# A change to a kernel

A Trainium2 kernel in raw Bass. Each change is traced through the code before it is run; then its result is given, and at the end why.

## The inputs

From the reference program:

~~~python
kernel_name = 'mk_adaln_ffn_d1_seqx_r8_1b29ed'
~~~

The reference program's inputs, by name, type and shape:

~~~text
x: float32 [128, 32, 128]
condB_tauraws: float32 [128]
cond_256: float32 [128, 32]
condB_bn2: float32 [128]
cond_1024: float32 [128, 128]
L0_cond_tau_ctx: float32 []
L0_cond_Wg: float32 [128, 256]
L0_cond_bg: float32 [128]
L0_cond_Wn1: float32 [32, 128]
L0_cond_bn1: float32 [32]
L0_cond_Wsoma: float32 [128, 128]
L0_cond_bsoma: float32 [128]
L0_cond_Wtemp: float32 [128, 128]
L0_cond_btemp: float32 [128]
L0_cond_Wout: float32 [128, 128]
L0_cond_gamma: float32 [128]
L0_cond_beta: float32 [128]
L0_ffn_w_router: float32 [128]
L0_ffn_W1: float32 [128, 512]
L0_ffn_b1: float32 [512]
L0_ffn_W2: float32 [512, 128]
L0_ffn_b2: float32 [128]
~~~

## The kernel

This version passes the check below. Parts that the changes do not touch are left out, as marked.

~~~python
from contextlib import ExitStack
import concourse.bass as bass
from concourse import mybir
P = 128
B, T, E, D, F, HN = 128, 32, 128, 128, 512, 32
# ... lines 6 to 19 stand in the diff
NF = F // P
BANK = 512
SLOT = 2 * BANK
NSLOT = 4
OW = E + 2
NP = 3
# ... lines 26 to 28 left out
F32 = mybir.dt.float32
F32R = mybir.dt.float32r
# ... lines 31 to 50 stand in the diff
    out, n = [], 0
    for i, step in enumerate(a):
        out.append(step)
        while n < len(b) and start + (end - start) * (n + 0.5) / len(b) <= (i + 1) / len(a):
# ... lines 55 to 68 stand in the diff
RING = [(s, i) for s in STEPS if s[0] in READERS for i in range(2 if s[0] == "state" else 1)]
USE = {u: n for n, u in enumerate(RING)}
def filled(step, i=0):
    return USE[step, i] // NSLOT + 1
def reads_before(step, i=0):
    n = USE[step, i]
# ... lines 75 to 80 stand in the diff
        def sb(name, shape, dt=F32):
            return ctx.enter_context(nc.sbuf_tensor(name, shape, dt))
# ... lines 83 to 85 left out
        ident = sb("ident", [P, P])
        ones = sb("ones", [P, P])
# ... lines 88 to 94 left out
        w1_sb = sb("w1_sb", [P, F])
        w2_sb = sb("w2_sb", [P, NF, E])
        turned_w = sb("turned_w", [P, 3 * P + HN])
        wgx_t, wgc_t, wsoma_t = (turned_w[:, i * P:(i + 1) * P] for i in range(3))
        wn1_t = turned_w[:, 3 * P:3 * P + HN]
        wn2_t = sb("wn2_t", [HN, D])
        wtemp_t = sb("wtemp_t", [P, E])
        wout_t = sb("wout_t", [P, OW])
        bg, bsoma, btemp = sb("bg", [P, 1]), sb("bsoma", [P, 1]), sb("btemp", [P, 1])
        bn1, bn2 = sb("bn1", [HN, 1]), sb("bn2", [P, 1])
        gamma_c, beta_c, router = sb("gamma_c", [P, 1]), sb("beta_c", [P, 1]), sb("router", [P, 1])
        b1_c = sb("b1_c", [P, NF])
        gamma_r, beta_r, b2_r = sb("gamma_r", [P, E]), sb("beta_r", [P, E]), sb("b2_r", [P, E])
# ... lines 108 to 113 stand in the diff
        blend_w = sb("blend_w", [P, E])
        decayed_hi, decayed_lo = sb("decayed_hi", [P, L, E], F32R), sb("decayed_lo", [P, L, E], F32R)
        powers = sb("powers", [P, L + 1])
        tail_row = sb("tail_row", [P, BT, T])
        tail = sb("tail", [P, D])
        rw = sb("rw", [P, 2])
# ... lines 120 to 130 stand in the diff
        state = sb("state", [P, BT, QT, E])
        carried = sb("carried", [P, 2, BR, L])
        prod = sb("prod", [P, NP, SLOT])
        prod_res = sb("prod_res", [P, NT, E])
        o_sb = sb("o_sb", [P, 2, NT, OW])
        stats = sb("stats", [P, NT, 6])
        small = sb("small", [P, 10, NT])
        score = sb("score", [P, T])
        score_b = sb("score_b", [P, T])
        compared = sb("compared", [P, 2, T, T], BF16)
        gt, eq = compared[:, 0], compared[:, 1]
        ctx_decay = compared[:, :, :, :].rearrange("p i t u -> p (i t u)").bitcast(F32)
        rank_b = sb("rank_b", [P, T])
        rank_n = sb("rank_n", [P, T])
        weight = sb("weight", [P, NT])
        pick = sb("pick", [P, NT, SEL])
        pick_t = sb("pick_t", [P, NS, P])
        hid_t = sb("hid_t", [P, NSEL])
        down = sb("down", [P, NS, E])
        h1 = o_sb[0:HN].rearrange("p i n w -> p i (n w)")[:, :, 0:COLS]
        decayed = state[:, :, :, :].rearrange("p b n e -> p (b n) e")
        x_in = [sem(f"x_in{r}") for r in range(R)]
        wa_in, ba_in, tau_in, wb_in, rest_in = (sem(n) for n in ("wa_in", "ba_in", "tau_in", "wb_in", "rest_in"))
        own_pool, own_dve = sem("own_pool"), sem("own_dve")
# ... lines 155 to 161 left out
        gated_done, split_done = sem("gated_done"), sem("split_done")
        hi_done = sem("hi_done")
        acc_done = sem("acc_done")
        sg_done = sem("sg_done")
        var_done, std_done = sem("var_done"), sem("std_done")
        norm_done = sem("norm_done")
        score_done, sig_done = sem("score_done"), sem("sig_done")
# ... lines 169 to 195 stand in the diff
            return r * L + i
# ... lines 197 to 211 stand in the diff
                         allow_slow_non_contiguous=True).then_inc(rest_in, 16)
            sp.dma_start(gamma_r[:, :], row(gamma)).then_inc(rest_in, 16)
            sp.dma_start(beta_r[:, :], row(beta)).then_inc(rest_in, 16)
            sp.dma_start(b2_r[:, :], row(b_2)).then_inc(rest_in, 16)
# ... lines 216 to 222 stand in the diff
            nc.gpsimd.memset(ident[:, :], 0.0).then_inc(own_pool, 1)
            nc.gpsimd.memset(ones[:, :], 1.0).then_inc(own_pool, 1)
# ... lines 225 to 240 left out
            for step in STEPS:
# ... lines 242 to 279 stand in the diff
                             (btemp[:, :], col(b_temp)), (gamma_c[:, :], col(gamma)), (beta_c[:, :], col(beta)),
                             (router[:, :], col(w_router))):
                act.dma_start(dst, src).then_inc(wb_in, 16)
            for step in STEPS:
# ... lines 284 to 290 stand in the diff
                    act.wait_ge(alphas_done, 2)
                    nc.scalar.activation(sexp[:, :], blend_t[:, :], ACT.Exp, bias=smax[:, :],
                                         accum_out=ssum[:, :]).then_inc(exped, 1)
                    act.wait_ge(ba_in, 4 * 16)
# ... lines 295 to 323 stand in the diff
                elif kind == "carry":
                    if r >= 2 and k == 0:
                        act.wait_ge(acc_done, sums_to(r - 1, 0))
# ... lines 327 to 336 stand in the diff
                        act.wait_ge(res_done, r - 1)
                        act.wait_ge(full(last), filled(last))
                    src = slot(step).rearrange("p (h n) -> p h n", h=2)[:, :, 0:2 * OW]
# ... lines 340 to 367 stand in the diff
            own = [0]
            def settled():
                own[0] += 1
                return own[0]
# ... lines 372 to 375 left out
            for step in STEPS:
                kind, r, k = step
                if kind in ("turn_a", "turn_b", "turn_c", "turn_d", "nat", "unit", "down", "scatter"):
                    dve.wait_ge(full(step), filled(step))
# ... lines 380 to 385 stand in the diff
                    nc.vector.reciprocal(alphas[:, :], tau_s[:, :]).then_inc(own_dve, 1)
                    dve.wait_ge(own_dve, settled())
# ... lines 388 to 398 left out
                elif kind == "alpha":
# ... lines 400 to 412 left out
                    nc.vector.tensor_tensor(rw[:, 0:1], gamma_c[:, :], router[:, :], ALU.mult)
                    nc.vector.tensor_tensor(rw[:, 1:2], beta_c[:, :], router[:, :], ALU.mult).then_inc(tabled, 1)
# ... lines 415 to 427 stand in the diff
                                            ALU.subtract).then_inc(tabled, 1)
                elif kind == "turn_d":
                    nc.vector.tensor_copy(wout_t[:, E:E + 2], slot(step)[:, 0:2]).then_inc(read(step), 1)
                    nc.vector.tensor_copy(rsum[:, :], slot(step)[:, 2:4]).then_inc(read(step), 1)
# ... lines 432 to 442 stand in the diff
                    if r >= 2:
                        last = ("unit", r - 2, LAGS[-1])
# ... lines 445 to 465 stand in the diff
                        nc.vector.tensor_tensor(
                            state[:, 2 * i:2 * i + 2].rearrange("p b n e -> p (b n) e"),
                            slot(step, i).rearrange("p (n e) -> p n e", e=E),
                            blend_w[:, None, :].to_broadcast([P, 2 * QT, E]), ALU.mult).then_inc(read(step, i), 1)
                elif kind == "unit":
                    dve.wait_ge(gated_done, r + 1)
                    if k:
                        n = r * (L - 1) + LAGS.index(k) - 1
# ... lines 474 to 487 stand in the diff
                    for n in range(k * QT, (k + 1) * QT):
                        last = nc.vector.bn_stats(stats[:, n, :], o_sb[:, r % 2, n, 0:E])
# ... lines 490 to 497 stand in the diff
                    dve.wait_ge(own_dve, settled())
                    nc.vector.tensor_tensor(s[2], s[1], s[1], ALU.mult).then_inc(own_dve, 1)
                    dve.wait_ge(own_dve, settled())
                    nc.vector.scalar_tensor_tensor(out=s[4], in0=s[2], scalar=E / 4.0, in1=s[3],
                                                   op0=ALU.mult, op1=ALU.add).then_inc(own_dve, 1)
                    dve.wait_ge(own_dve, settled())
# ... lines 504 to 519 stand in the diff
                    nc.vector.transpose(score_b[:, :], score[:, :]).then_inc(own_dve, 1)
                    dve.wait_ge(own_dve, settled())
# ... lines 522 to 526 left out
                elif kind == "rank":
# ... lines 528 to 533 left out
                    nc.vector.tensor_reduce(rank_b[:, :], gt[:, :, :], AX_X, ALU.add).then_inc(own_dve, 1)
                    dve.wait_ge(own_dve, settled())
# ... lines 536 to 561 stand in the diff
            for step in STEPS:
# ... lines 563 to 565 left out
                for i in range(2 if kind == "state" else 1):
# ... lines 567 to 573 stand in the diff
                    for i, w in enumerate((wg_in[:, 0:E], wg_in[:, E:2 * E], wsoma_in[:, :])):
# ... lines 575 to 586 left out
                elif kind == "turn_d":
                    pe.wait_ge(tabled, 2)
                    nc.tensor.matmul(dst[:, 0:2], wout_in[:, :], rw[:, :], start=True, stop=True)
# ... lines 590 to 608 stand in the diff
                        last = nc.tensor.matmul(dst[:, half], wn2_t[:, :], h1[:, r % 2, half], start=True, stop=True)
# ... lines 610 to 622 stand in the diff
                            rows = slice(b * T, b * T + L)
                            to = slot(step, b // 2)[:, b % 2 * BANK + n * E:][:, 0:E]
# ... lines 625 to 629 left out
                elif kind == "carry":
                    for i in range(2):
                        pe.wait_ge(read(("state", r, k), i), reads_after(("state", r, k), i))
                    for n in range(QT):
                        for b in range(BT):
                            i = n * BT + b
                            last = nc.tensor.matmul(dst[:, i * L:(i + 1) * L], state[:, b, n, :],
                                                    powers[:, 1:L + 1], start=True, stop=True)
# ... lines 638 to 688 stand in the diff
                                                start=True, stop=True)
                last.then_inc(full(step), 1)
# ... lines 691 to 712 left out
~~~

## The check

Each version is built for the chip and then run in the instruction-level simulator with its race detector on. The run must end, and the outputs must be finite and agree with the reference within bounds. A version can fail by a data race, a semaphore race, a deadlock, NaN or inf, wrong values, a read of memory that it has not written, or a refusal by the build. The simulator fills memory that was never written with NaN and refuses most reads of bytes that still belong to an earlier tile.

## Change 1, to the kernel above

~~~diff
--- before.py
+++ after.py
@@ -6,14 +6,17 @@
 TOPK = T // 2
 L = T // 2
 NCH = T // L
-R = 4
-BR = B // R
-COLS = BR * T
 BT = P // T
-NT = COLS // P
 QT = 4
-NQ = NT // QT
 BQ = BT * QT
+QUADS = (1, 2, 2, 2, 1)
+BEFORE = tuple(sum(QUADS[:r]) for r in range(len(QUADS) + 1))
+R = len(QUADS)
+assert BEFORE[R] * BQ == B
+NQ = max(QUADS)
+NT = NQ * QT
+COLS = NT * P
+BR = NQ * BQ
 SEL = BT * TOPK
 NSEL = NT * SEL
 NS = NSEL // P
@@ -31,20 +34,29 @@
 BF16 = mybir.dt.bfloat16
 REST = 6 * 16
 WB = 7 * 16
-def stage_a(r0, r1):
-    both = (r0, r1)
-    return ([("xt", r, 0) for r in both] + [("context", r, 0) for r in both]
-            + [(kind, r, 0) for r in both for kind in ("soma", "h1")]
-            + [(kind, r, 0) for r in both for kind in ("wg", "mod")])
+def tiles(r):
+    return QUADS[r] * QT
+def per_quad(kind, r):
+    return [(kind, r, k) for k in range(QUADS[r])]
+def stage_a(r):
+    return [("xt", r, 0), ("context", r, 0), ("soma", r, 0), ("h1", r, 0), ("wg", r, 0), ("mod", r, 0)]
 def unit(r, *lags):
     return [("unit", r, lag) for lag in lags]
 def stage_b(r):
-    return ([("split", r, 0), ("nat", r, 0)] + unit(r, 0, 12, 1, 15) + [("state", r, 0)] + unit(r, 2, 13)
-            + [("nat", r, 1)] + unit(r, 3, 14) + [("carry", r, 0)] + unit(r, 4, 11) + [("state", r, 1)]
-            + unit(r, 5, 10, 6) + [("carry", r, 1)] + unit(r, 9, 7, 8) + [("sum", r, 0)])
+    last = QUADS[r] - 1
+    steps = [("split", r, 0), ("nat", r, 0)] + unit(r, 0, 12, 1, 15) + [("state", r, 0)] + unit(r, 2, 13)
+    if last:
+        steps += [("nat", r, 1)]
+    steps += unit(r, 3, 14) + [("carry", r, 0)] + unit(r, 4, 11)
+    if last:
+        steps += [("state", r, 1)]
+    steps += unit(r, 5, 10, 6)
+    if last:
+        steps += [("carry", r, 1)]
+    return steps + unit(r, 9, 7, 8) + [("sum", r, 0)]
 def stage_c1(r):
-    return [("gate", r, 0), ("out", r, 0), ("out", r, 1), ("var", r, 0), ("score", r, 0), ("rank", r, 0),
-            ("normed", r, 0), ("rank", r, 1), ("pick", r, 0)]
+    return ([("gate", r, 0)] + per_quad("out", r) + [("var", r, 0), ("score", r, 0), ("rank", r, 0),
+            ("normed", r, 0), ("rank", r, 1), ("pick", r, 0), ("residual", r, 0)])
 def stage_c2(r):
     return [("gather", r, 0), ("up", r, 0), ("up", r, 1), ("down", r, 0), ("scatter", r, 0)]
 def merged(a, b, start=0.0, end=1.0):
@@ -55,14 +67,16 @@
             out.append(b[n])
             n += 1
     return out + b[n:]
-FIRST = stage_a(0, 1)
-STEPS = ([("turn_a", 0, 0)] + FIRST[:2] + [("turn_b", 0, 0)] + FIRST[2:5] + [("alpha", 0, 0)] + FIRST[5:]
-         + [("turn_c", 0, 0), ("turn_d", 0, 0)]
-         + merged(stage_b(0), stage_a(2, 3))
-         + merged(stage_b(1), stage_c1(0), 0.2, 1.0)
-         + merged(merged(stage_b(2), stage_c2(0), 0.0, 0.5), stage_c1(1), 0.2, 1.0)
-         + merged(merged(stage_b(3), stage_c2(1), 0.0, 0.5), stage_c1(2), 0.2, 1.0)
-         + merged(stage_c2(2), stage_c1(3), 0.0, 1.0) + stage_c2(3))
+STEPS = ([("turn_a", 0, 0), ("xt", 0, 0), ("decay", 0, 0), ("context", 0, 0), ("soma", 0, 0), ("h1", 0, 0),
+          ("turn_b", 0, 0), ("xt", 1, 0), ("alpha", 0, 0), ("wg", 0, 0), ("turn_c", 0, 0), ("mod", 0, 0),
+          ("tables", 0, 0), ("context", 1, 0), ("turn_d", 0, 0)]
+         + merged(stage_b(0), stage_a(1)[2:] + stage_a(2))
+         + merged(stage_b(1), stage_a(3) + stage_a(4), 0.0, 0.6)
+         + merged(stage_b(2), stage_c1(0) + stage_c1(1), 0.0, 1.0)
+         + merged(stage_b(3), stage_c2(0) + stage_c2(1) + stage_c1(2), 0.0, 1.0)
+         + merged(stage_b(4), stage_c2(2) + stage_c1(3), 0.0, 1.0)
+         + merged(stage_c2(3), stage_c1(4), 0.0, 1.0) + stage_c2(4))
+QUAD = [(r, k) for r in range(R) for k in range(QUADS[r])]
 READERS = {"turn_a": 2, "turn_b": 2, "turn_c": 2, "turn_d": 2, "xt": 1, "soma": 1, "h1": 1, "wg": 1, "mod": 1,
            "nat": 2, "state": 1, "carry": 1, "unit": 1, "gate": 1, "out": 1, "gather": 2, "up": 2, "down": 1,
            "scatter": 1}
@@ -75,6 +89,9 @@
     return sum(READERS[s[0]] for s, _ in RING[n % NSLOT:n:NSLOT])
 def reads_after(step, i=0):
     return reads_before(step, i) + READERS[step[0]]
+H1_LAST = {r % 2: r for kind, r, k in STEPS if kind == "mod"}
+assert all(STEPS.index(("mod", r, 0)) < STEPS.index(("out", p, 0)) for p, r in H1_LAST.items())
+assert max(STEPS.index(("context", r, 0)) for r in range(R)) < STEPS.index(("rank", 0, 0))
 def adaln_ffn(nc, x, tau_raws, w_n2, b_n2, blend, tau_ctx, w_g, b_g, w_n1, b_n1, w_soma, b_soma,
               w_temp, b_temp, w_out, gamma, beta, w_router, w_1, b_1, w_2, b_2, out):
     with ExitStack() as ctx:
@@ -108,6 +125,7 @@
         taus = sb("taus", [P, 2])
         tau_e, tau_s, alphas = sb("tau_e", [P, 2]), sb("tau_s", [P, 2]), sb("alphas", [P, 2])
         alpha, alpha_ctx = alphas[:, 0:1], alphas[:, 1:2]
+        warm = sb("warm", [P, 1])
         smax, ssum, srec = sb("smax", [P, 1]), sb("ssum", [P, 1]), sb("srec", [P, 1])
         sexp = sb("sexp", [P, P])
         blend_t = sb("blend_t", [P, P])
@@ -120,11 +138,11 @@
         rsum = sb("rsum", [P, 2])
         rank_of = sb("rank_of", [P, SEL])
         before = sb("before", [P, T, T], BF16)
-        x_nat = sb("x_nat", [P, R, NT, E])
-        x_t = sb("x_t", [P, R, COLS])
-        ctx_acc = sb("ctx_acc", [P, R, COLS])
-        gm = sb("gm", [P, R, 2, COLS])
-        soma = sb("soma", [P, R, COLS])
+        x_nat = sb("x_nat", [P, B // BT, E])
+        x_t = sb("x_t", [P, B * T])
+        ctx_acc = sb("ctx_acc", [P, B * T])
+        gm = sb("gm", [P, 2 * B * T])
+        soma = sb("soma", [P, B * T])
         mod_hi, mod_lo = sb("mod_hi", [P, 2, COLS], F32R), sb("mod_lo", [P, 2, COLS], F32R)
         mod_nat = sb("mod_nat", [P, 2, QT, D])
         gated_nat = sb("gated_nat", [P, 2, QT, E])
@@ -169,27 +187,38 @@
         pick_done = sem("pick_done")
         res_done, xb_done = sem("res_done"), sem("xb_done")
         y_out = sem("y_out")
-        x_dram = x.rearrange("b t e -> (b t) e").rearrange("(r n p) e -> r p n e", p=P, n=NT)
-        y_dram = out.rearrange("b t e -> (b t) e").rearrange("(r n p) e -> r p n e", p=P, n=NT)
+        x_dram = x.rearrange("b t e -> (b t) e").rearrange("(n p) e -> p n e", p=P)
+        y_dram = out.rearrange("b t e -> (b t) e").rearrange("(n p) e -> p n e", p=P)
         def col(v):
             return v.rearrange("(p o) -> p o", o=1)
         def row(v):
             return v.rearrange("(o n) -> o n", o=1).to_broadcast([P, v.shape[0]])
         def slot(step, i=0):
             return ring[:, USE[step, i] % NSLOT, :]
+        def cols_of(step):
+            return slot(step)[:, 0:tiles(step[1]) * P]
         def full(step, i=0):
             return slot_full[USE[step, i] % NSLOT]
         def read(step, i=0):
             return slot_read[USE[step, i] % NSLOT]
-        gated = gm[:, :, 0, :]
-        sig = gm[:, :, 1, :]
-        inner = gm[:, :, :, :].rearrange("p r m n -> p r (m n)")
-        def lagged(buf, lag, shift=0):
+        def tiles_of(buf, r):
+            return buf[:, BEFORE[r] * QT:BEFORE[r + 1] * QT]
+        def part(buf, r, first=0, last=None):
+            last = tiles(r) * P if last is None else last
+            return buf[:, BEFORE[r] * BANK + first:BEFORE[r] * BANK + last]
+        def gated(r):
+            return gm[:, 2 * BEFORE[r] * BANK:][:, 0:QUADS[r] * BANK]
+        def sig(r):
+            return gm[:, (2 * BEFORE[r] + QUADS[r]) * BANK:][:, 0:QUADS[r] * BANK]
+        def inner(r, first, last):
+            return gm[:, 2 * BEFORE[r] * BANK + first:2 * BEFORE[r] * BANK + last]
+        def lagged(buf, r, lag, shift=0):
             t0 = shift * lag
-            return buf.rearrange("p (h b t) -> p h t b", h=2, t=L)[:, :, t0:t0 + L - lag, :]
-        def in_slot(buf, lag):
-            n = (L - lag) * NCH * BR // 2
-            return buf.rearrange("p (h n) -> p h n", h=2)[:, :, 0:n].rearrange("p h (t b) -> p h t b", t=L - lag)
+            return buf.rearrange("p (h b t) -> p h t b", h=QUADS[r], t=L)[:, :, t0:t0 + L - lag, :]
+        def in_slot(buf, r, lag):
+            n = (L - lag) * NCH * BQ
+            return buf[:, 0:QUADS[r] * BANK].rearrange("p (h n) -> p h n", h=QUADS[r])[:, :, 0:n].rearrange(
+                "p h (t b) -> p h t b", t=L - lag)
         LAGS = [k for kind, r, k in STEPS if kind == "unit" and r == 0]
         assert LAGS[0] == 0
         def sums_to(r, i):
@@ -197,15 +226,16 @@
         block = ctx.enter_context(nc.Block())
         @block.sync
         def _(sp):
-            sp.dma_start(x_nat[:, 0], x_dram[0]).then_inc(x_in[0], 16)
+            sp.dma_start(tiles_of(x_nat, 0), tiles_of(x_dram, 0)).then_inc(x_in[0], 16)
             sp.dma_start(wn1_in[:, :], w_n1).then_inc(wa_in, 16)
             sp.dma_start(wn2_in[:, :], w_n2).then_inc(wa_in, 16)
             sp.dma_start(taus[:, 1:2], tau_ctx.to_broadcast([P, 1])).then_inc(tau_in, 16)
-            sp.dma_start(x_nat[:, 1], x_dram[1]).then_inc(x_in[1], 16)
+            sp.dma_start(tiles_of(x_nat, 1), tiles_of(x_dram, 1)).then_inc(x_in[1], 16)
             sp.dma_start(bg[:, :], col(b_g)).then_inc(ba_in, 16)
             sp.dma_start(bn2[:, :], col(b_n2)).then_inc(ba_in, 16)
-            sp.dma_start(x_nat[:, 2], x_dram[2]).then_inc(x_in[2], 16)
-            sp.dma_start(x_nat[:, 3], x_dram[3]).then_inc(x_in[3], 16)
+            sp.dma_start(tiles_of(x_nat, 2), tiles_of(x_dram, 2)).then_inc(x_in[2], 16)
+            sp.dma_start(tiles_of(x_nat, 3), tiles_of(x_dram, 3)).then_inc(x_in[3], 16)
+            sp.dma_start(tiles_of(x_nat, 4), tiles_of(x_dram, 4)).then_inc(x_in[4], 16)
             sp.dma_start(w1_sb[:, :], w_1).then_inc(rest_in, 16)
             sp.dma_start(w2_sb[:, :, :], w_2.rearrange("(k p) e -> p k e", p=P)).then_inc(rest_in, 16)
             sp.dma_start(b1_c[:, :], b_1.rearrange("(k p) -> p k", p=P),
@@ -216,7 +246,7 @@
             for r in range(R):
                 step = ("scatter", r, 0)
                 sp.wait_ge(read(step), reads_after(step))
-                sp.dma_start(y_dram[r], x_nat[:, r]).then_inc(y_out, 16)
+                sp.dma_start(tiles_of(y_dram, r), tiles_of(x_nat, r)).then_inc(y_out, 16)
             sp.wait_ge(y_out, R * 16)
         @block.gpsimd
         def _(pool):
@@ -242,38 +272,39 @@
                 kind, r, k = step
                 if kind == "xt":
                     pool.wait_ge(read(step), reads_after(step))
-                    nc.gpsimd.tensor_tensor(x_nat[:, r], x_nat[:, r], beta_r[:, None, :].to_broadcast([P, NT, E]),
+                    x_r = tiles_of(x_nat, r)
+                    nc.gpsimd.tensor_tensor(x_r, x_r, beta_r[:, None, :].to_broadcast([P, tiles(r), E]),
                                             ALU.add).then_inc(xb_done, 1)
                 elif kind == "unit" and k > 0:
                     i = LAGS.index(k)
                     n = r * (L - 1) + i - 1
-                    dst = lagged(ctx_acc[:, r, :], k, shift=1)
+                    dst = lagged(part(ctx_acc, r), r, k, shift=1)
                     pool.wait_ge(read(step), reads_after(step))
                     if i > 1:
                         pool.wait_ge(acc_done, sums_to(r, i - 1))
-                    nc.gpsimd.tensor_tensor(dst, dst, in_slot(prod[:, n % NP, :], k), ALU.add).then_inc(acc_done, 1)
+                    nc.gpsimd.tensor_tensor(dst, dst, in_slot(prod[:, n % NP, :], r, k), ALU.add).then_inc(acc_done, 1)
                 elif kind == "sum":
-                    for q in range(NQ):
+                    for q in range(QUADS[r]):
                         pool.wait_ge(read(("carry", r, q)), reads_after(("carry", r, q)))
                     pool.wait_ge(acc_done, sums_to(r, L - 1))
-                    dst = ctx_acc[:, r, :].rearrange("p (b t) -> p b t", t=T)[:, :, L:]
-                    nc.gpsimd.tensor_tensor(dst, dst, carried[:, r % 2], ALU.add).then_inc(acc_done, 1)
-                elif kind == "pick":
-                    pool.wait_ge(norm_done, (r + 1) * NT)
+                    dst = part(ctx_acc, r).rearrange("p (b t) -> p b t", t=T)[:, :, L:]
+                    nc.gpsimd.tensor_tensor(dst, dst, carried[:, r % 2, 0:QUADS[r] * BQ], ALU.add).then_inc(acc_done, 1)
+                elif kind == "residual":
+                    pool.wait_ge(norm_done, BEFORE[r + 1] * QT)
                     if r:
                         pool.wait_ge(res_done, r)
-                    nc.gpsimd.tensor_tensor(prod_res[:, :, :], o_sb[:, r % 2, :, 0:E],
-                                            gamma_r[:, None, :].to_broadcast([P, NT, E]),
+                    nc.gpsimd.tensor_tensor(prod_res[:, 0:tiles(r), :], o_sb[:, r % 2, 0:tiles(r), 0:E],
+                                            gamma_r[:, None, :].to_broadcast([P, tiles(r), E]),
                                             ALU.mult).then_inc(own_pool, 1)
                     pool.wait_ge(own_pool, 6 + r)
                     pool.wait_ge(xb_done, r + 1)
-                    nc.gpsimd.tensor_tensor(x_nat[:, r], x_nat[:, r], prod_res[:, :, :],
+                    nc.gpsimd.tensor_tensor(tiles_of(x_nat, r), tiles_of(x_nat, r), prod_res[:, 0:tiles(r), :],
                                             ALU.add).then_inc(res_done, 1)
         @block.scalar
         def _(act):
             act.dma_start(wg_in[:, :], w_g).then_inc(wa_in, 16)
+            act.dma_start(taus[:, 0:1], col(tau_raws)).then_inc(tau_in, 16)
             act.dma_start(wsoma_in[:, :], w_soma).then_inc(wa_in, 16)
-            act.dma_start(taus[:, 0:1], col(tau_raws)).then_inc(tau_in, 16)
             act.dma_start(bsoma[:, :], col(b_soma)).then_inc(ba_in, 16)
             act.dma_start(bn1[:, :], col(b_n1)).then_inc(ba_in, 16)
             for dst, src in ((blend_in[:, :], blend), (wtemp_in[:, :], w_temp), (wout_in[:, :], w_out),
@@ -284,7 +315,7 @@
                 kind, r, k = step
                 if kind in ("xt", "soma", "h1", "wg", "mod", "nat", "carry", "gate", "out", "gather", "up"):
                     act.wait_ge(full(step), filled(step))
-                if kind == "turn_a":
+                if kind == "decay":
                     act.wait_ge(tau_in, 2 * 16)
                     nc.scalar.activation(tau_e[:, :], taus[:, :], ACT.Exp).then_inc(exped, 1)
                 elif kind == "turn_b":
@@ -295,29 +326,31 @@
                 elif kind == "turn_d":
                     act.wait_ge(wb_in, WB)
                 elif kind == "xt":
-                    nc.scalar.activation(x_t[:, r, :], slot(step), ACT.Copy).then_inc(read(step), 1)
+                    nc.scalar.activation(part(x_t, r), cols_of(step), ACT.Copy).then_inc(read(step), 1)
                 elif kind == "soma":
-                    nc.scalar.activation(soma[:, r, :], slot(step), ACT.Gelu, bias=bsoma[:, :]).then_inc(read(step), 1)
+                    nc.scalar.activation(part(soma, r), cols_of(step), ACT.Gelu,
+                                         bias=bsoma[:, :]).then_inc(read(step), 1)
                 elif kind == "h1":
                     if r >= 2:
                         last = ("mod", r - 2, 0)
                         act.wait_ge(full(last), filled(last))
-                    nc.scalar.activation(h1[:, r % 2, :], slot(step)[0:HN, :], ACT.Gelu,
+                    nc.scalar.activation(h1[:, r % 2, 0:tiles(r) * P], cols_of(step)[0:HN], ACT.Gelu,
                                          bias=bn1[:, :]).then_inc(read(step), 1)
                 elif kind == "wg":
-                    nc.scalar.activation(gated[:, r, :], slot(step), ACT.Sigmoid, bias=bg[:, :]).then_inc(read(step), 1)
+                    nc.scalar.activation(gated(r), cols_of(step), ACT.Sigmoid, bias=bg[:, :]).then_inc(read(step), 1)
                 elif kind == "mod":
-                    nc.scalar.activation(sig[:, r, :], slot(step), ACT.Sigmoid, bias=bn2[:, :]).then_inc(read(step), 1)
+                    nc.scalar.activation(sig(r), cols_of(step), ACT.Sigmoid, bias=bn2[:, :]).then_inc(read(step), 1)
                 elif kind == "split":
                     act.wait_ge(read(("mod", r, 0)), reads_after(("mod", r, 0)))
                     if r >= 2:
                         last = ("unit", r - 2, LAGS[-1])
                         act.wait_ge(full(last), filled(last))
-                    nc.scalar.activation(mod_hi[:, r % 2, :], sig[:, r, :], ACT.Copy, bias=0.5).then_inc(hi_done, 1)
+                    nc.scalar.activation(mod_hi[:, r % 2, 0:tiles(r) * P], sig(r), ACT.Copy,
+                                         bias=0.5).then_inc(hi_done, 1)
                 elif kind == "nat":
-                    q = r * NQ + k
+                    q = BEFORE[r] + k
                     if q >= 2:
-                        last = ("state", (q - 2) // NQ, (q - 2) % NQ)
+                        last = ("state", *QUAD[q - 2])
                         act.wait_ge(full(last, 1), filled(last, 1))
                     nc.scalar.activation(gated_nat[:, q % 2, :, :].rearrange("p n e -> p (n e)"),
                                          slot(step)[:, BANK:], ACT.Copy).then_inc(read(step), 1)
@@ -327,10 +360,11 @@
                     dst = carried[:, r % 2, k * BQ:(k + 1) * BQ, :].rearrange("p b t -> p (b t)")
                     nc.scalar.activation(dst, slot(step)[:, 0:BQ * L], ACT.Copy).then_inc(read(step), 1)
                 elif kind == "gate":
-                    nc.scalar.activation(x_t[:, r, :], slot(step), ACT.Sigmoid, bias=btemp[:, :]).then_inc(read(step), 1)
+                    nc.scalar.activation(part(x_t, r), cols_of(step), ACT.Sigmoid,
+                                         bias=btemp[:, :]).then_inc(read(step), 1)
                 elif kind == "out":
                     if r < 2 and k == 0:
-                        last = ("mod", r + 2, 0)
+                        last = ("mod", H1_LAST[r], 0)
                         act.wait_ge(full(last), filled(last))
                     elif k == 0:
                         last = ("gather", r - 2, 0)
@@ -340,28 +374,31 @@
                     dst = o_sb[:, r % 2, k * QT:(k + 1) * QT, :].rearrange("p (h n) w -> p h (n w)", h=2)
                     nc.scalar.activation(dst, src, ACT.Copy).then_inc(read(step), 1)
                 elif kind == "var":
+                    nc.scalar.activation(warm[:, :], ones[:, 0:1], ACT.Sqrt)
                     act.wait_ge(var_done, r + 1)
-                    nc.scalar.activation(small[:, 6, :], small[:, 5, :], ACT.Sqrt).then_inc(std_done, 1)
-                elif kind == "score":
+                    nc.scalar.activation(small[:, 6, 0:tiles(r)], small[:, 5, 0:tiles(r)], ACT.Sqrt).then_inc(std_done, 1)
+                elif kind == "normed":
                     act.wait_ge(score_done, r + 1)
-                    nc.scalar.activation(small[:, 9, :], score[:, 0:NT], ACT.Sigmoid).then_inc(sig_done, 1)
-                elif kind == "normed":
-                    for n in range(NT):
+                    for n in range(tiles(r)):
                         nc.scalar.activation(o_sb[:, r % 2, n, 0:E], o_sb[:, r % 2, n, 0:E], ACT.Identity,
                                              bias=small[:, 8, n:n + 1],
                                              scale=small[:, 7, n:n + 1]).then_inc(norm_done, 1)
+                    nc.scalar.activation(small[:, 9, 0:tiles(r)], score[:, 0:tiles(r)], ACT.Tanh,
+                                         scale=0.5).then_inc(sig_done, 1)
                 elif kind == "gather":
-                    nc.scalar.activation(hid_t[:, :], slot(step)[:, 0:BANK], ACT.Identity, bias=beta_c[:, :],
+                    nc.scalar.activation(hid_t[:, 0:tiles(r) * SEL], slot(step)[:, 0:tiles(r) * SEL], ACT.Identity, bias=beta_c[:, :],
                                          scale=gamma_c[:, :]).then_inc(read(step), 1)
-                    nc.scalar.activation(pick_t[:, :, :].rearrange("p n k -> p (n k)"), slot(step)[:, BANK:],
+                    nc.scalar.activation(pick_t[:, 0:tiles(r) // 2, :].rearrange("p n k -> p (n k)"),
+                                         slot(step)[:, BANK:BANK + tiles(r) // 2 * P],
                                          ACT.Copy).then_inc(read(step), 1)
                 elif kind == "up":
                     if r == 0 and k == 0:
                         act.wait_ge(rest_in, REST)
+                    n_sel = tiles(r) * SEL
                     for i in range(2):
                         f = 2 * k + i
-                        nc.scalar.activation(inner[:, r, f * NSEL:(f + 1) * NSEL],
-                                             slot(step)[:, i * BANK:(i + 1) * BANK], ACT.Gelu_apprx_tanh,
+                        nc.scalar.activation(inner(r, f * n_sel, (f + 1) * n_sel),
+                                             slot(step)[:, i * BANK:i * BANK + n_sel], ACT.Gelu_apprx_tanh,
                                              bias=b1_c[:, f:f + 1]).then_inc(read(step), 1)
         @block.vector
         def _(dve):
@@ -380,6 +417,7 @@
                 if kind == "turn_a":
                     nc.vector.tensor_copy(turned_w[:, :], slot(step)[:, 0:3 * P + HN]).then_inc(read(step), 1)
                     nc.vector.tensor_copy(wn2_t[:, :], slot(step)[0:HN, BANK:BANK + P]).then_inc(read(step), 1)
+                elif kind == "decay":
                     dve.wait_ge(exped, 1)
                     nc.vector.tensor_scalar(tau_s[:, :], tau_e[:, :], 1.0, None, ALU.add).then_inc(own_dve, 1)
                     dve.wait_ge(own_dve, settled())
@@ -415,13 +453,13 @@
                 elif kind == "turn_c":
                     nc.vector.tensor_copy(blend_w[:, :], slot(step)[:, 0:P]).then_inc(read(step), 1)
                     nc.vector.tensor_copy(tail[:, :], slot(step)[:, P:2 * P]).then_inc(read(step), 1)
-                    dve.wait_ge(read(step), reads_after(step))
-                    nc.vector.tensor_copy(decayed[:, 0, :], blend_w[:, :]).then_inc(own_dve, 1)
-                    dve.wait_ge(own_dve, settled())
-                    for lag in range(1, L):
-                        nc.vector.tensor_scalar(decayed[:, lag, :], decayed[:, lag - 1, :], alpha, None,
-                                                ALU.mult).then_inc(own_dve, 1)
-                        dve.wait_ge(own_dve, settled())
+                elif kind == "tables":
+                    turned = ("turn_c", 0, 0)
+                    dve.wait_ge(read(turned), reads_after(turned))
+                    nc.vector.tensor_tensor(decayed, blend_w[:, None, :].to_broadcast([P, L, E]),
+                                            powers[:, 0:L, None].to_broadcast([P, L, E]),
+                                            ALU.mult).then_inc(own_dve, 1)
+                    dve.wait_ge(own_dve, settled())
                     nc.vector.tensor_copy(decayed_hi[:, :, :], decayed).then_inc(own_dve, 1)
                     dve.wait_ge(own_dve, settled())
                     nc.vector.tensor_tensor(decayed_lo[:, :, :], decayed, decayed_hi[:, :, :].bitcast(F32),
@@ -432,11 +470,11 @@
                 elif kind == "context":
                     dve.wait_ge(alphas_done, 1)
                     dve.wait_ge(read(("xt", r, 0)), reads_after(("xt", r, 0)))
-                    nc.vector.tensor_tensor_scan(ctx_acc[:, r, :], ctx_decay, x_t[:, r, :], 0.0, ALU.mult,
+                    nc.vector.tensor_tensor_scan(part(ctx_acc, r), ctx_decay[:, 0:tiles(r) * P], part(x_t, r), 0.0, ALU.mult,
                                                  ALU.add).then_inc(ctx_done, 1)
                 elif kind == "wg":
                     dve.wait_ge(read(step), reads_after(step))
-                    nc.vector.tensor_tensor(gated[:, r, :], gated[:, r, :], x_t[:, r, :],
+                    nc.vector.tensor_tensor(gated(r), gated(r), part(x_t, r),
                                             ALU.mult).then_inc(gated_done, 1)
                 elif kind == "split":
                     dve.wait_ge(read(("mod", r, 0)), reads_after(("mod", r, 0)))
@@ -445,21 +483,21 @@
                         dve.wait_ge(full(last), filled(last))
                     dve.wait_ge(hi_done, r + 1)
                     nc.vector.scalar_tensor_tensor(
-                        out=mod_lo[:, r % 2, :], in0=sig[:, r, :], scalar=0.5, in1=mod_hi[:, r % 2, :].bitcast(F32),
-                        op0=ALU.add, op1=ALU.subtract).then_inc(split_done, 1)
+                        out=mod_lo[:, r % 2, 0:tiles(r) * P], in0=sig(r), scalar=0.5,
+                        in1=mod_hi[:, r % 2, 0:tiles(r) * P].bitcast(F32), op0=ALU.add, op1=ALU.subtract).then_inc(split_done, 1)
                 elif kind == "nat":
-                    q = r * NQ + k
+                    q = BEFORE[r] + k
                     if q >= 2:
-                        last = ("state", (q - 2) // NQ, (q - 2) % NQ)
+                        last = ("state", *QUAD[q - 2])
                         dve.wait_ge(full(last, 1), filled(last, 1))
                     nc.vector.scalar_tensor_tensor(
                         out=mod_nat[:, q % 2], in0=slot(step)[:, 0:BANK].rearrange("p (n d) -> p n d", n=QT),
                         scalar=0.5, in1=tail[:, None, :].to_broadcast([P, QT, D]), op0=ALU.add,
                         op1=ALU.mult).then_inc(read(step), 1)
                 elif kind == "state":
-                    q = r * NQ + k
+                    q = BEFORE[r] + k
                     if q:
-                        last = ("carry", (q - 1) // NQ, (q - 1) % NQ)
+                        last = ("carry", *QUAD[q - 1])
                         dve.wait_ge(full(last), filled(last))
                     for i in range(2):
                         dve.wait_ge(full(step, i), filled(step, i))
@@ -474,14 +512,14 @@
                         if n >= NP:
                             m = n - NP
                             dve.wait_ge(acc_done, sums_to(m // (L - 1), m % (L - 1) + 1))
-                        dst = in_slot(prod[:, n % NP, :], k)
+                        dst = in_slot(prod[:, n % NP, :], r, k)
                     else:
-                        dst = lagged(ctx_acc[:, r, :], 0)
-                    nc.vector.tensor_tensor(dst, in_slot(slot(step), k), lagged(gated[:, r, :], k),
+                        dst = lagged(part(ctx_acc, r), r, 0)
+                    nc.vector.tensor_tensor(dst, in_slot(slot(step), r, k), lagged(gated(r), r, k),
                                             ALU.mult).then_inc(read(step), 1)
                 elif kind == "gate":
                     dve.wait_ge(read(step), reads_after(step))
-                    nc.vector.tensor_tensor(x_t[:, r, :], x_t[:, r, :], soma[:, r, :],
+                    nc.vector.tensor_tensor(part(x_t, r), part(x_t, r), part(soma, r),
                                             ALU.mult).then_inc(sg_done, 1)
                 elif kind == "out":
                     dve.wait_ge(read(step), reads_after(step))
@@ -490,8 +528,8 @@
                     last.then_inc(own_dve, 1)
                     dve.wait_ge(own_dve, settled())
                 elif kind == "var":
-                    m_e, v_e, m_o, v_o = (stats[:, :, i] for i in (1, 2, 4, 5))
-                    s = [small[:, i, :] for i in range(10)]
+                    s = [small[:, i, 0:tiles(r)] for i in range(10)]
+                    m_e, v_e, m_o, v_o = (stats[:, 0:tiles(r), i] for i in (1, 2, 4, 5))
                     nc.vector.tensor_tensor(s[0], m_e, m_o, ALU.add)
                     nc.vector.tensor_tensor(s[3], v_e, v_o, ALU.add)
                     nc.vector.tensor_tensor(s[1], m_e, m_o, ALU.subtract).then_inc(own_dve, 1)
@@ -504,16 +542,17 @@
                     nc.vector.tensor_scalar(s[5], s[4], 1.0 / E, 1e-5, ALU.mult, ALU.add).then_inc(var_done, 1)
                 elif kind == "score":
                     dve.wait_ge(std_done, r + 1)
+                    s = [small[:, i, 0:tiles(r)] for i in range(10)]
                     nc.vector.reciprocal(s[7], s[6]).then_inc(own_dve, 1)
                     dve.wait_ge(own_dve, settled())
                     nc.vector.scalar_tensor_tensor(out=s[8], in0=s[0], scalar=-0.5, in1=s[7],
                                                    op0=ALU.mult, op1=ALU.mult)
-                    nc.vector.tensor_tensor(s[3], o_sb[:, r % 2, :, E], s[7], ALU.mult).then_inc(own_dve, 1)
+                    nc.vector.tensor_tensor(s[3], o_sb[:, r % 2, 0:tiles(r), E], s[7], ALU.mult).then_inc(own_dve, 1)
                     dve.wait_ge(own_dve, settled())
                     nc.vector.scalar_tensor_tensor(out=s[4], in0=s[8], scalar=rsum[:, 0:1], in1=s[3],
                                                    op0=ALU.mult, op1=ALU.add).then_inc(own_dve, 1)
                     dve.wait_ge(own_dve, settled())
-                    nc.vector.tensor_scalar(score[:, 0:NT], s[4], rsum[:, 1:2], None,
+                    nc.vector.tensor_scalar(score[:, 0:tiles(r)], s[4], rsum[:, 1:2], None,
                                             ALU.add).then_inc(score_done, 1)
                 elif kind == "rank" and k == 0:
                     dve.wait_ge(score_done, r + 1)
@@ -536,26 +575,32 @@
                     nc.vector.transpose(rank_n[:, :], rank_b[:, :]).then_inc(own_dve, 1)
                     dve.wait_ge(own_dve, settled())
                 elif kind == "pick":
-                    nc.vector.tensor_tensor(pick[:, :, :], rank_of[:, None, :].to_broadcast([P, NT, SEL]),
-                                            rank_n[:, 0:NT, None].to_broadcast([P, NT, SEL]),
+                    n = tiles(r)
+                    nc.vector.tensor_tensor(pick[:, 0:n, :], rank_of[:, None, :].to_broadcast([P, n, SEL]),
+                                            rank_n[:, 0:n, None].to_broadcast([P, n, SEL]),
                                             ALU.is_equal).then_inc(pick_done, 1)
                     dve.wait_ge(sig_done, r + 1)
-                    nc.vector.scalar_tensor_tensor(out=weight[:, :], in0=rank_n[:, 0:NT], scalar=float(TOPK),
-                                                   in1=small[:, 9, :], op0=ALU.is_lt,
+                    nc.vector.tensor_scalar(weight[:, 0:n], small[:, 9, 0:n], 0.5, 0.5, ALU.mult,
+                                            ALU.add).then_inc(own_dve, 1)
+                    dve.wait_ge(own_dve, settled())
+                    nc.vector.scalar_tensor_tensor(out=weight[:, 0:n], in0=rank_n[:, 0:n], scalar=float(TOPK),
+                                                   in1=weight[:, 0:n], op0=ALU.is_lt,
                                                    op1=ALU.mult).then_inc(own_dve, 1)
                     dve.wait_ge(own_dve, settled())
                 elif kind == "down":
                     dve.wait_ge(rest_in, REST)
                     nc.vector.tensor_tensor(
-                        down[:, :, :], slot(step)[:, 0:BANK].rearrange("p (n e) -> p n e", e=E),
-                        b2_r[:, None, :].to_broadcast([P, NS, E]), ALU.add).then_inc(read(step), 1)
+                        down[:, 0:tiles(r) // 2, :],
+                        slot(step)[:, 0:tiles(r) // 2 * E].rearrange("p (n e) -> p n e", e=E),
+                        b2_r[:, None, :].to_broadcast([P, tiles(r) // 2, E]), ALU.add).then_inc(read(step), 1)
                 elif kind == "scatter":
                     dve.wait_ge(res_done, r + 1)
-                    for n in range(NT):
+                    for n in range(tiles(r)):
+                        res = x_nat[:, BEFORE[r] * QT + n, :]
                         src = slot(step)[:, n % 2 * BANK + n // 2 * E:][:, 0:E]
                         last = nc.vector.scalar_tensor_tensor(
-                            out=x_nat[:, r, n, :], in0=src, scalar=weight[:, n:n + 1], in1=x_nat[:, r, n, :],
-                            op0=ALU.mult, op1=ALU.add)
+                            out=res, in0=src, scalar=weight[:, n:n + 1], in1=res, op0=ALU.mult,
+                            op1=ALU.add)
                     last.then_inc(read(step), 1)
         @block.tensor
         def _(pe):
@@ -567,7 +612,7 @@
                     if reads_before(step, i):
                         pe.wait_ge(read(step, i), reads_before(step, i))
                 dst = slot(step)
-                banks = [slice(i * BANK, (i + 1) * BANK) for i in range(2)]
+                banks = [slice(i * BANK, (i + 1) * BANK) for i in range(QUADS[r])]
                 if kind == "turn_a":
                     pe.wait_ge(wa_in, 4 * 16)
                     pe.wait_ge(consts, 1)
@@ -590,19 +635,20 @@
                     last = nc.tensor.matmul(dst[:, 2:4], ones[:, :], rw[:, :], start=True, stop=True)
                 elif kind == "xt":
                     pe.wait_ge(x_in[r], 16)
-                    for n in range(NT):
-                        last = nc.tensor.transpose(dst[:, n * P:(n + 1) * P], x_nat[:, r, n, :], ident[:, :])
+                    for n in range(tiles(r)):
+                        last = nc.tensor.transpose(dst[:, n * P:(n + 1) * P], x_nat[:, BEFORE[r] * QT + n, :],
+                                                   ident[:, :])
                 elif kind in ("soma", "h1"):
                     pe.wait_ge(read(("turn_a", 0, 0)), reads_after(("turn_a", 0, 0)))
                     pe.wait_ge(read(("xt", r, 0)), reads_after(("xt", r, 0)))
                     w, rows = (wsoma_t, P) if kind == "soma" else (wn1_t, HN)
                     for half in banks:
-                        last = nc.tensor.matmul(dst[0:rows, half], w, x_t[:, r, half], start=True, stop=True)
+                        last = nc.tensor.matmul(dst[0:rows, half], w, part(x_t, r, half.start, half.stop), start=True, stop=True)
                 elif kind == "wg":
                     pe.wait_ge(ctx_done, r + 1)
                     for half in banks:
-                        nc.tensor.matmul(dst[:, half], wgx_t, x_t[:, r, half], start=True, stop=False)
-                        last = nc.tensor.matmul(dst[:, half], wgc_t, ctx_acc[:, r, half], start=False, stop=True)
+                        nc.tensor.matmul(dst[:, half], wgx_t, part(x_t, r, half.start, half.stop), start=True, stop=False)
+                        last = nc.tensor.matmul(dst[:, half], wgc_t, part(ctx_acc, r, half.start, half.stop), start=False, stop=True)
                 elif kind == "mod":
                     pe.wait_ge(read(("h1", r, 0)), reads_after(("h1", r, 0)))
                     for half in banks:
@@ -610,13 +656,13 @@
                 elif kind == "nat":
                     pe.wait_ge(gated_done, r + 1)
                     pe.wait_ge(read(("mod", r, 0)), reads_after(("mod", r, 0)))
-                    for i, src in enumerate((sig, gated)):
+                    for i, src in enumerate((sig(r), gated(r))):
                         for n in range(QT):
-                            tile = src[:, r, (k * QT + n) * P:(k * QT + n + 1) * P]
+                            tile = src[:, (k * QT + n) * P:(k * QT + n + 1) * P]
                             last = nc.tensor.transpose(dst[:, i * BANK + n * P:i * BANK + (n + 1) * P], tile,
                                                        ident[:, :])
                 elif kind == "state":
-                    q = r * NQ + k
+                    q = BEFORE[r] + k
                     pe.wait_ge(read(("nat", r, k)), reads_after(("nat", r, k)))
                     for n in range(QT):
                         for b in range(BT):
@@ -638,51 +684,54 @@
                 elif kind == "unit":
                     pe.wait_ge(split_done, r + 1)
                     pe.wait_ge(tabled, 3)
-                    to = in_slot(dst, k)
+                    to = in_slot(dst, r, k)
                     parts = ((decayed_lo, mod_hi), (decayed_hi, mod_lo), (decayed_hi, mod_hi))
                     for i, (w, m) in enumerate(parts):
-                        src = lagged(m[:, r % 2, :], k)
-                        for h in range(2):
+                        src = lagged(m[:, r % 2, 0:tiles(r) * P], r, k)
+                        for h in range(QUADS[r]):
                             last = nc.tensor.matmul(to[:, h], w[:, k, :], src[:, h], start=(i == 0),
                                                     stop=(i == len(parts) - 1))
                 elif kind == "gate":
                     pe.wait_ge(acc_done, (r + 1) * L)
                     for half in banks:
-                        last = nc.tensor.matmul(dst[:, half], wtemp_t[:, :], ctx_acc[:, r, half],
+                        last = nc.tensor.matmul(dst[:, half], wtemp_t[:, :], part(ctx_acc, r, half.start, half.stop),
                                                 start=True, stop=True)
                 elif kind == "out":
                     pe.wait_ge(sg_done, r + 1)
                     for n in range(QT):
                         at = n // 2 * BANK + n % 2 * OW
-                        tile = x_t[:, r, (k * QT + n) * P:(k * QT + n + 1) * P]
+                        tile = part(x_t, r, (k * QT + n) * P, (k * QT + n + 1) * P)
                         last = nc.tensor.matmul(dst[:, at:at + OW], tile, wout_t[:, :], start=True, stop=True)
                 elif kind == "gather":
                     pe.wait_ge(pick_done, r + 1)
-                    pe.wait_ge(norm_done, (r + 1) * NT)
-                    for n in range(NS):
+                    pe.wait_ge(norm_done, BEFORE[r + 1] * QT)
+                    for n in range(tiles(r) // 2):
                         nc.tensor.transpose(dst[:, BANK + n * P:BANK + (n + 1) * P],
                                             pick[:, 2 * n:2 * n + 2, :].rearrange("p n k -> p (n k)"), ident[:, :])
-                    for n in range(NT):
+                    for n in range(tiles(r)):
                         last = nc.tensor.matmul(dst[:, n * SEL:(n + 1) * SEL], o_sb[:, r % 2, n, 0:E], pick[:, n, :],
                                                 start=True, stop=True)
                 elif kind == "up":
                     pe.wait_ge(read(("gather", r, 0)), reads_after(("gather", r, 0)))
                     pe.wait_ge(rest_in, REST)
-                    for i, half in enumerate(banks):
+                    n_sel = tiles(r) * SEL
+                    for i in range(2):
                         f = 2 * k + i
-                        last = nc.tensor.matmul(dst[:, half], w1_sb[:, f * P:(f + 1) * P], hid_t[:, :],
+                        last = nc.tensor.matmul(dst[:, i * BANK:i * BANK + n_sel], w1_sb[:, f * P:(f + 1) * P],
+                                                hid_t[:, 0:n_sel],
                                                 start=True, stop=True)
                 elif kind == "down":
                     for i in range(2):
                         pe.wait_ge(read(("up", r, i)), reads_after(("up", r, i)))
-                    for n in range(NS):
+                    for n in range(tiles(r) // 2):
                         for f in range(NF):
-                            src = inner[:, r, f * NSEL + n * P:f * NSEL + (n + 1) * P]
+                            at = f * tiles(r) * SEL + n * P
+                            src = inner(r, at, at + P)
                             last = nc.tensor.matmul(dst[:, n * E:(n + 1) * E], src, w2_sb[:, f, :],
                                                     start=(f == 0), stop=(f == NF - 1))
                 elif kind == "scatter":
                     pe.wait_ge(read(("down", r, 0)), reads_after(("down", r, 0)))
-                    for n in range(NT):
+                    for n in range(tiles(r)):
                         rows = slice(n % 2 * SEL, (n % 2 + 1) * SEL)
                         last = nc.tensor.matmul(dst[:, n % 2 * BANK + n // 2 * E:][:, 0:E],
                                                 pick_t[rows, n // 2, :], down[rows, n // 2, :],
~~~

### Trace

1. The hunks in diff order:
   - Constants: `QUADS = (1, 2, 2, 2, 1)`, R = 5, `NT` = 8 as a maximum, with `BEFORE` as offsets.
   - Stage lists and `STEPS`: new kinds `decay`, `tables` and `residual`, and new merges. Two asserts and `H1_LAST` are added.
   - Buffers: `warm` is added; `x_nat`, `x_t`, `ctx_acc`, `gm` and `soma` are flattened.
   - Helpers: `tiles_of`, `part`, `gated(r)`, `sig(r)`, `inner`, `lagged`, `in_slot`.
   - SP: five loads and five stores.
   - Pool: sized operands; the residual moves out of `pick`.
   - ACT: sized operands, a warm Sqrt, and Sigmoid replaced by Tanh after `normed`.
   - DVE: `tables` as one multiply, sized operands, and a two-step `weight`.
   - PE: loops sized by `tiles(r)`, and `banks` by `QUADS[r]`.

2. Sizes. `BEFORE` = 0,1,3,5,7,8, and `BEFORE[5] * BQ` = 8·16 = 128 = B, so the assert holds. `COLS` = 1024 and `BR` = 32, as before. `x_t` had 4·1024 columns and now has 128·32 = 4096. `gm` has 8192 against 4·2·1024. Only `warm` grows SBUF.

3. Do the flat halves overlap? For r = 0, gated is columns 0:512 and sig 512:1024. For r = 1, gated starts at 1024 and sig at (2+2)·512 = 2048, ending at 3072. For r = 4, gated starts at 7168 and sig at 7680, ending at 8192. `inner(4, ...)` needs 4·4·64 = 1024 columns from 7168, ending at 8192. These tile exactly.

4. `in_slot` for lag 15 gives n = 1·2·16 = 32 columns per bank; lag 0 gives 16·32 = 512, one full bank. With one quad, h = 1. Each matmul names one `h`, so its output stays in one bank and within the 512-column limit of the Trainium skill's PSUM page. `lagged` splits 512·Q columns into h = Q, b = 32, t = 16, which agrees.

5. Is `h1`, an alias of `o_sb`, free when `out` writes it? `H1_LAST` is {0: 4, 1: 3}. `out(0)` on ACT waits for `full` of `mod(4)`, and `out(1)` for that of `mod(3)`. Stages a(3) and a(4) are merged into `stage_b(1)`, before any `out`, so both waits are satisfiable. `out(2)` waits for `gather(0)`, which its section lists earlier. That alias closes.

6. `ctx_decay` aliases `compared`. All `context` steps come before `rank(0)`, by assert, and both run on DVE. The last scan also signals `ctx_done`, which PE waits on for `wg`; that chain leads to the later steps DVE waits for. This closes.

7. `tables` reads `powers` and `blend_w`. `dve.wait_ge(read(turned), reads_after(turned))` covers `blend_w`. The writers of `powers` stand in left-out lines, so their last wait cannot be followed here. The broadcast operands fit `[P, L, E]`.

8. Tanh: weight = 0.5·tanh(score/2) + 0.5 equals the sigmoid. ACT writes `small[:, 9]` in `normed` and raises `sig_done`; DVE waits `sig_done >= r + 1` before reading it. Does this block? ACT's `normed` needs only `score_done`, raised by DVE before `rank`. It does not. The same wait holds DVE's `score(1)` until ACT has finished reading `small[:, 7]`, `small[:, 8]` and `score` for r = 0.

9. Residual on Pool: `own_pool` 6 + r follows five earlier increments, the remaining ones being in left-out lines. `norm_done` thresholds are 4, 12, 20, 28, 32, which match 4, 8, 8, 8, 4 activations. `prod_res` is reused only after `res_done >= r`. Fine.

10. Now the single buffers across rounds. `pick = sb("pick", [P, NT, SEL])` and `weight = sb("weight", [P, NT])` have no round index. In the new list the third merge is `merged(stage_b(2), stage_c1(0) + stage_c1(1), 0.0, 1.0)`, while `stage_c2(0)` appears only in the following one. So `pick(1)` precedes `gather(0)` and `scatter(0)`. What used to separate them? Formerly `stage_c2(0)` took the first half of `stage_b(2)`'s section and `pick(1)` came at its end. DVE waited for `full` of `scatter(0)` before it, and PE fills `scatter(0)` after `gather(0)`.

11. Placement. `stage_b(2)` has 24 steps and the c1 list 9 + 10 = 19. `pick(1)` is index 17, at 17.5/19 = 0.921, so it follows step 23 of 24, `unit(2, 8)`. In the next merge the second list has 5 + 5 + 10 = 20 steps; `gather(0)`, at 0.025, follows `split(3)`.

12. Which waits does PE meet between `unit(2, 8)` and `gather(0)`? `sum`, `split`, `pick` and `residual` have no PE work. The ring uses before `gather(0)` are `unit 8`, `unit 7`, `unit 9` and `carry(2, 1)`, since the last c1 ring step, `out(1, 1)`, lies at 11.5/19 = 0.605. The gather slot therefore needs the ACT read of `carry(2, 1)`. Then come `pe.wait_ge(pick_done, r + 1)` = 1, met by `pick(0)`, and `norm_done >= 4`, met by round 0. None of these follows DVE's second pick.

13. On DVE, `pick(1)` writes `pick[:, 0:8, :]` with no wait on `full` of `gather(0)` in the printed branch. PE's `gather(0)` reads `pick[:, 0:4, :]` in transposes and matmuls. Neither direction is ordered. The Trainium skill's architecture overview says that engines run in parallel and meet only through semaphores, so this is an unsynchronised write against a read.

14. Could a left-out line of `rank` hold DVE for `gather(0)`? Such a wait in round 1 would sit before DVE's work for the last units of round 2, while PE reaches `gather(0)` only after those; that tends to a hang, not a repair. The printed lines show no such wait.

15. `weight` goes wrong even in program order. DVE runs `pick(0)`, then `pick(1)` overwriting columns 0:8, and later `scatter(0)` with `scalar=weight[:, n:n + 1]`, n = 0..3. Round 0 gets the scores of round 1: finite but wrong at the end. This value error appears after `gather(0)`.

16. Remaining places: ACT's `warm` write is read by nobody, and its input `ones` comes from an early Pool memset whose completion the first PE fills presumably depend on, through left-out lines. `hid_t`, `pick_t` and `down` are reused only after c2(0), since c2(0) and c2(1) are sequential.

17. Weighing: both faults come from moving `stage_c1(1)` ahead of `stage_c2(0)`. The unordered access to `pick` is met before `scatter(0)` consumes the wrong `weight`, and the race detector should report it ahead of any comparison. Expected failure: a data race on `pick` between DVE and PE, with wrong values as the alternative.

Verdict before the run: it fails with a data race (chance of passing: 4 in 100).

### Result

The version failed with a data race.

~~~text
RaceCondition: Single-core race (core 0)
READ(bsoma) without proper synchronization with prior op WRITE(bsoma) that updates ba_in to 16, but this READ only waited on ba_in >= 0. The prior op is SDMA packets on HWDGE queue of Activation (qActDynamicHW) engines 0,1,2,3,4,5,6,7,8,9,10,11,12,13,14,15 (#3 on engine 0).
Prior Instruction I-381 : ACT DMACopy out=[dt.float32@bsoma_set:[[1, 128], [1, 1]]] in=[dt.float32@in_L0_cond_bsoma_dram_set:[[1, 128], [1, 1]]] queue=qActDynamicHW mode=Copy oob_is_err=True cce_op=AluOpType.bypass single_packet=False ant_dge_precooked=True  update:S[ba_in]+=16
Current Instruction I-395 : ACT Activation wait:S[slot_full2]>=1 out=[dt.float32@soma_set:[[4096, 128], [1, 512]]] in=[dt.float32@ring_set+2048:[[4096, 128], [1, 512]], dt.float32@bsoma_set:[[1, 128], [1, 1]], 1, 0] func=ActivationFunctionType.Gelu  update:S[slot_read2]++1
~~~

## Trying a fix

The current instruction is ACT's `soma` Gelu of round 0. It reads `bsoma` having waited on `ba_in` only to 0; the earlier DMA raises it to 16. The wait `act.wait_ge(ba_in, 4 * 16)` stands in ACT's `turn_b`, but the new `STEPS` puts `soma` and `h1` of round 0 before `turn_b`; formerly both followed it. `h1` reads `bn1` through the same gap. The full count 64 must be awaited earlier: `decay` precedes both, and all four loads are issued outside the step loops. Hidden behind this is the fault of steps 10 to 15: `pick(1)` overwrites `pick` and `weight` before `gather(0)` and `scatter(0)` read them. The last three steps of `stage_c1(1)` therefore have to follow `stage_c2(0)`; no buffer needs to grow.

~~~diff
--- before.py
+++ after.py
@@ -73,6 +73,6 @@
          + merged(stage_b(0), stage_a(1)[2:] + stage_a(2))
          + merged(stage_b(1), stage_a(3) + stage_a(4), 0.0, 0.6)
-         + merged(stage_b(2), stage_c1(0) + stage_c1(1), 0.0, 1.0)
-         + merged(stage_b(3), stage_c2(0) + stage_c2(1) + stage_c1(2), 0.0, 1.0)
+         + merged(stage_b(2), stage_c1(0) + stage_c1(1)[:-3], 0.0, 1.0)
+         + merged(stage_b(3), stage_c2(0) + stage_c1(1)[-3:] + stage_c2(1) + stage_c1(2), 0.0, 1.0)
          + merged(stage_b(4), stage_c2(2) + stage_c1(3), 0.0, 1.0)
          + merged(stage_c2(3), stage_c1(4), 0.0, 1.0) + stage_c2(4))
@@ -319,9 +319,9 @@
                     act.wait_ge(tau_in, 2 * 16)
                     nc.scalar.activation(tau_e[:, :], taus[:, :], ACT.Exp).then_inc(exped, 1)
+                    act.wait_ge(ba_in, 4 * 16)
                 elif kind == "turn_b":
                     act.wait_ge(alphas_done, 2)
                     nc.scalar.activation(sexp[:, :], blend_t[:, :], ACT.Exp, bias=smax[:, :],
                                          accum_out=ssum[:, :]).then_inc(exped, 1)
-                    act.wait_ge(ba_in, 4 * 16)
                 elif kind == "turn_d":
                     act.wait_ge(wb_in, WB)
~~~

`soma` and `h1` now follow the count of 64, which depends on no compute. DVE reaches `pick(1)` after waiting for `full` of `scatter(0)`, which PE fills after `gather(0)`, and after its own reads of `weight`. Every listed wait still names an earlier step, so no new deadlock appears. The main risk lies in left-out lines: the first column of `powers`, and columns 4 to 7 of `score` in round 0, may lack an initial write. That leaves a moderate chance. Chance of passing: 69 in 100.

The patched version failed with a data race.

~~~text
RaceCondition: Single-core race (core 0)
WRITE(weight) without proper synchronization with prior op READ(weight) which is DVE instruction #324, but this WRITE is only synchronized with DVE instructions through #323.
Prior Instruction I-1405 : DVE TensorScalarPtr wait:S[res_done]>=4 out=[dt.float32@x_nat_set+2560:[[4096, 128], [1, 128]]] in=[dt.float32@ring_set+1024:[[4096, 128], [1, 128]], dt.float32@weight_set:[[8, 128], [1, 1]], dt.float32@x_nat_set+2560:[[4096, 128], [1, 128]]] op0=AluOpType.mult reverse0=False op1=AluOpType.add reverse1=False apply_transpose=False is_tensor_scalar_addr=False is_scalar_tensor_tensor=True is_tensor_tensor_scan=False negate_second_output=False 
[cut]
~~~

### A second try, on top of the first

The run reports neither race that the first try was to mend and shows that another one they hid remains. The prior instruction is a DVE scatter: `res_done>=4` means r = 3, and `x_nat` offset 2560 is tile 20 = `BEFORE[3] * QT`, so it is n = 0. The later write of `weight` must be `pick(4)`; its own line is cut. In `merged(stage_c2(3), stage_c1(4), 0.0, 1.0)`, `rank(4, 1)` at 6.5/9 follows `down(3)`, while `pick(4)` at 7.5/9 follows `scatter(3)`. No settled wait lies between, so DVE is known complete only through #323. The change's merge and its new `tensor_scalar` into `weight` bring this about. DVE can await the scatter's own completion increment before writing. `scatter(r - 1)` precedes `pick(r)` in every round, so one wait mends all.

~~~diff
--- before.py
+++ after.py
@@ -581,4 +581,7 @@
                                             ALU.is_equal).then_inc(pick_done, 1)
                     dve.wait_ge(sig_done, r + 1)
+                    if r:
+                        last = ("scatter", r - 1, 0)
+                        dve.wait_ge(read(last), reads_after(last))
                     nc.vector.tensor_scalar(weight[:, 0:n], small[:, 9, 0:n], 0.5, 0.5, ALU.mult,
                                             ALU.add).then_inc(own_dve, 1)
~~~

The last multiply-add of `scatter(r - 1)` raises `read(last)`, so the wait covers every read of `weight`. DVE issued it earlier, so no deadlock follows. Later increments on that slot come after a PE fill that waits for the same count, so the semaphore stays orderly. The simulation reached round 4 without a complaint about unwritten memory; what remains is the last feed-forward round and the comparison of values, which rests partly on left-out initial writes. Chance of passing: 88 in 100.

The patched version passed the check.

The run confirms that the three edits together pass; it proves none of them alone, and the patched version was not run on a chip. The patch cures the faults. It gives up the overlap of three `stage_c1(1)` steps with `stage_b(2)`. "The last three steps of `stage_c1(1)` therefore have to follow" is false: `residual` need not, and with the second try's wait in place `rank(1, 1)` need not either, since it writes neither `pick` nor `weight`. "its new `tensor_scalar`" is not needed for the fault either: the old direct write would race too. Buffers indexed by `r % 2` could mend `pick` and `weight`.

## Why change 1 failed

The deciding rule for the first message comes from the skill's DMA page: only the full completion increment shows that the data has landed. Before the change `turn_b` stood ahead of `FIRST[2:5]`, so ACT had waited for all four `ba_in` biases before its first Gelu. Issuing the DMA earlier on the same ACT queue is no such proof. A chip could therefore read a stale bias; the early issue does not exclude it.

The second message needs another rule. Within the Vector engine a read after a write needs a wait or an explicit drain; the check asks the same for a write after a read, as the run shows. That a chip would give a wrong value for this write after a read is not shown by any run here. Before the change the final merge held nine `stage_c1(3)` steps, with `rank(3, 1)` at 7.5/9 and so behind `scatter(2)`; its settled waits lay before the `pick` step. In `stage_c1(4)` one `out` is gone and `residual` is added, which moves both steps one place forward.

The trace in hindsight. The forecast was right, but by a wrong cause. No step tests `bsoma` or `ba_in`. Step 17 decided it, and its "a data race on `pick` between DVE and PE" is false as the reported failure: the pair is the `bsoma` DMA and ACT's Gelu. Step 1 left out the reordering of `soma` and `turn_b` on ACT.

Recounted, steps 10 to 13 hold: 24 steps, 19 and 20 merged in, `pick(1)` after `unit(2, 8)`. The faults they and step 15 name are likely real in the failing version, but no run showed them: the first try mended them together with the reported race. No step recounted the merge of `stage_c2(3)` with `stage_c1(4)`, where the second run found the race on `weight` within DVE. The patched version passed with all three mended.

Step 14's "that tends to a hang" is false. With DVE held in a `rank` step of round 1, which comes after `unit(2, 6)`, PE could still fill units 9, 7 and 8 of round 2: their slots need only the reads of units 5, 10 and 6. The slot of `gather(0)` needs only ACT's read of `carry(2, 1)`, so such a wait could be met.

Steps 7, 9, 14 and 16 leaned on left-out lines.

To carry over. When a step list that drives every engine is reordered, list each wait that sits inside one step's branch but protects operands of other steps, such as DMA-loaded biases or a single buffer reused each round, and check that it, or another wait that gives the same order, still comes between the accesses it orders, also where both are on one engine.
